# Overlap of the second layer's weight product and final layer norm with the tail of its edge aggregation, with new homes for the product sums and the result ring

A Trainium2 kernel in raw Bass, reviewed for correctness before it was run.

## The reference

~~~python
import numpy as np
import jax
import jax.numpy as jnp
def _softmax(x, axis=-1):
    return jax.nn.softmax(x, axis=axis)
def _gelu(x):
    return jax.nn.gelu(x, approximate=True)
def _silu(x):
    return jax.nn.silu(x)
def _sigmoid(x):
    return jax.nn.sigmoid(x)
def _layernorm(x, axis=-1, eps=1e-05):
    m = jnp.mean(x, axis=axis, keepdims=True)
    v = jnp.var(x, axis=axis, keepdims=True)
    return (x - m) / jnp.sqrt(v + eps)
def _scatter_add(tgt, idx, src, axis=0):
    return tgt.at[idx].add(src)
def _segment_sum(src, seg, n):
    return jax.ops.segment_sum(src, seg, n)
kernel_name = 'mk_gnn_resnorm_d2_gnn_r8_118ed0'
def setup_inputs(seed: int=0):
    np.random.seed(seed)
    _w = jnp.asarray
    def _rec_inputs():
        import jax
        import jax.numpy as jnp
        _gk = jax.random.key(seed)
        x = -0.0002117 + 1 * jax.random.normal(jax.random.fold_in(_gk, 1), (6250, 256), jnp.float32)
        _s = jax.random.randint(jax.random.fold_in(_gk, 2), (50000,), 0, 6250, jnp.int32)
        _d = jax.random.randint(jax.random.fold_in(_gk, 3), (50000,), 0, 6250, jnp.int32)
        _loop = jnp.arange(6250, dtype=jnp.int32)
        src = jnp.concatenate([_s, _d, _loop])
        dst = jnp.concatenate([_d, _s, _loop])
        _o = jnp.argsort(dst, stable=True)
        src = src[_o]
        dst = dst[_o]
        edge_weight = jax.random.uniform(jax.random.fold_in(_gk, 13), (106250,), jnp.float32, 0.0, 0.999998)
        edge_weight_n2 = jax.random.uniform(jax.random.fold_in(_gk, 14), (106250,), jnp.float32, 0.0, 0.999998)
        return (x, src, dst, edge_weight, edge_weight_n2)
    x, src, dst, edge_weight, edge_weight_n2 = _rec_inputs()
    def _L0_gnn_setup():
        import jax, jax.numpy as jnp
        import numpy as np
        N_NODES = 12500
        N_EDGES = 100000
        DIM = 256
        EPS = 1e-05
        key = jax.random.key(seed)
        ks = jax.random.split(key, 12)
        H = DIM
        s = 1.0 / np.sqrt(H)
        s2 = 1.0 / np.sqrt(2 * H)
        return {'feat': jax.random.normal(ks[0], (N_NODES, DIM), dtype=jnp.float32), 'src': jax.random.randint(ks[1], (N_EDGES,), 0, N_NODES, dtype=jnp.int32), 'dst': jax.random.randint(ks[2], (N_EDGES,), 0, N_NODES, dtype=jnp.int32), 'iw': jax.random.uniform(ks[3], (N_EDGES,), dtype=jnp.float32), 'ow': jax.random.uniform(ks[4], (N_EDGES,), dtype=jnp.float32), 'gamma': jnp.ones((DIM,), jnp.float32), 'beta': jnp.zeros((DIM,), jnp.float32), 'W_in': jax.random.uniform(ks[5], (H, H), jnp.float32, -s, s), 'b_in': jax.random.uniform(ks[6], (H,), jnp.float32, -s, s), 'W_out': jax.random.uniform(ks[7], (H, H), jnp.float32, -s, s), 'b_out': jax.random.uniform(ks[8], (H,), jnp.float32, -s, s), 'W_x2i': jax.random.uniform(ks[9], (2 * H, 2 * H), jnp.float32, -s2, s2), 'b_x2i': jax.random.uniform(ks[10], (2 * H,), jnp.float32, -s2, s2), 'W_h2h': jax.random.uniform(ks[11], (H, 2 * H), jnp.float32, -s, s)}
    _L0_gnn_all = _L0_gnn_setup()
    _L0_gnn_in = {k: v for k, v in _L0_gnn_all.items() if k in ('gamma', 'beta', 'W_in', 'b_in', 'W_out', 'b_out', 'W_x2i', 'b_x2i', 'W_h2h')}
    del _L0_gnn_all
    def _L1_gnn_setup():
        import jax, jax.numpy as jnp
        import numpy as np
        N = 12500
        E = 400000
        F_IN = 256
        F_OUT = 256
        def _spmm(edge_index, edge_weight, x, n):
            dst, src = (edge_index[0], edge_index[1])
            msg = edge_weight[:, None] * x[src]
            return jax.ops.segment_sum(msg, dst, num_segments=n)
        key = jax.random.key(seed)
        k1, k2, k3, k4, k5 = jax.random.split(key, 5)
        feature = jax.random.normal(k1, (N, F_IN), dtype=jnp.float32)
        edge_index = jax.random.randint(k2, (2, E), 0, N)
        edge_weight = jax.random.uniform(k3, (E,), dtype=jnp.float32)
        stdv = 1.0 / np.sqrt(F_OUT)
        weight = jax.random.uniform(k4, (F_IN, F_OUT), dtype=jnp.float32, minval=-stdv, maxval=stdv)
        bias = jax.random.uniform(k5, (F_OUT,), dtype=jnp.float32, minval=-stdv, maxval=stdv)
        return {'feature': feature, 'edge_weight': edge_weight, 'weight': weight, 'bias': bias, 'edge_index': edge_index, 'mode': 2}
    _L1_gnn_all = _L1_gnn_setup()
    _L1_gnn_in = {k: v for k, v in _L1_gnn_all.items() if k in ('weight', 'bias')}
    del _L1_gnn_all
    return {'x': x, 'src': src, 'dst': dst, 'edge_weight': edge_weight, 'edge_weight_n2': edge_weight_n2, 'L0_gnn_gamma': _L0_gnn_in['gamma'], 'L0_gnn_beta': _L0_gnn_in['beta'], 'L0_gnn_W_in': _L0_gnn_in['W_in'], 'L0_gnn_b_in': _L0_gnn_in['b_in'], 'L0_gnn_W_out': _L0_gnn_in['W_out'], 'L0_gnn_b_out': _L0_gnn_in['b_out'], 'L0_gnn_W_x2i': _L0_gnn_in['W_x2i'], 'L0_gnn_b_x2i': _L0_gnn_in['b_x2i'], 'L0_gnn_W_h2h': _L0_gnn_in['W_h2h'], 'L1_gnn_weight': _L1_gnn_in['weight'], 'L1_gnn_bias': _L1_gnn_in['bias']}
def reference(x, src, dst, edge_weight, edge_weight_n2, L0_gnn_gamma, L0_gnn_beta, L0_gnn_W_in, L0_gnn_b_in, L0_gnn_W_out, L0_gnn_b_out, L0_gnn_W_x2i, L0_gnn_b_x2i, L0_gnn_W_h2h, L1_gnn_weight, L1_gnn_bias):
    import jax
    import jax.numpy as jnp
    def _L0_gnn_ref(feat, src, dst, iw, ow, gamma, beta, W_in, b_in, W_out, b_out, W_x2i, b_x2i, W_h2h):
        import jax, jax.numpy as jnp
        import numpy as np
        N_NODES = 12500
        N_EDGES = 100000
        DIM = 256
        EPS = 1e-05
        N = feat.shape[0]
        num_steps = 1
        mean = jnp.mean(feat, axis=0)
        var = jnp.var(feat, axis=0)
        h = (feat - mean) * jax.lax.rsqrt(var + EPS) * gamma + beta
        for _ in range(num_steps):
            feat_in = h @ W_in + b_in
            feat_out = h @ W_out + b_out
            a_in = jax.ops.segment_sum(feat_in[src] * iw[:, None], dst, num_segments=N)
            a_out = jax.ops.segment_sum(feat_out[dst] * ow[:, None], src, num_segments=N)
            a = jnp.concatenate((a_in, a_out), axis=1)
            xi = a @ W_x2i + b_x2i
            hh = h @ W_h2h
            i_i, i_n = jnp.split(xi, 2, axis=1)
            h_i, h_n = jnp.split(hh, 2, axis=1)
            input_gate = jax.nn.sigmoid(i_i + h_i)
            new_gate = jnp.tanh(i_n + h_n)
            h = new_gate + input_gate * (h - new_gate)
        return h
    def _L1_gnn_ref(feature, edge_weight, weight, bias, edge_index, mode):
        import jax, jax.numpy as jnp
        import numpy as np
        N = 12500
        E = 400000
        F_IN = 256
        F_OUT = 256
        def _spmm(edge_index, edge_weight, x, n):
            dst, src = (edge_index[0], edge_index[1])
            msg = edge_weight[:, None] * x[src]
            return jax.ops.segment_sum(msg, dst, num_segments=n)
        if mode in (1, 2):
            feature = feature - jnp.mean(feature, axis=0, keepdims=True)
        if mode == 2:
            std = jnp.std(feature, axis=0, ddof=1) + 0.0001
            feature = feature / std
        support = _spmm(edge_index, edge_weight, feature, feature.shape[0])
        output = support @ weight
        return output + bias
    edge_index = jnp.stack([src, dst])
    x = _layernorm(x + _L0_gnn_ref(x, src, dst, edge_weight, edge_weight_n2, L0_gnn_gamma, L0_gnn_beta, L0_gnn_W_in, L0_gnn_b_in, L0_gnn_W_out, L0_gnn_b_out, L0_gnn_W_x2i, L0_gnn_b_x2i, L0_gnn_W_h2h), axis=-1)
    x = _layernorm(x + _L1_gnn_ref(x, edge_weight, L1_gnn_weight, L1_gnn_bias, edge_index, 2), axis=-1)
    return x
_drawn_inputs = setup_inputs
def setup_inputs(seed=0):
    import zlib
    import numpy as np
    out = dict(_drawn_inputs(seed))
    spreads = {'L0_gnn_gamma': (1.0, 0.2), 'L0_gnn_beta': (0.0, 0.1)}
    factors = {'L0_gnn_b_x2i': 8.0}
    for name, (base, spread) in spreads.items():
        noise = np.random.default_rng([zlib.crc32(name.encode()), seed]).standard_normal(out[name].shape)
        drawn = base * np.exp(spread * noise) if base else spread * noise
        out[name] = jnp.asarray(drawn.astype(out[name].dtype))
    for name, factor in factors.items():
        out[name] = (out[name] * factor).astype(out[name].dtype)
    return out
~~~

## The kernel before

This version passed the check below.

Parts that the change does not touch are left out, as marked.

~~~python
import concourse.bass as bass
import concourse.mybir as mybir
from contextlib import ExitStack
P = 128
N, D, E = 6250, 256, 106250
NT = -(-N // P)
NTP = NT + 1
FULL = N // P
TAIL = N - FULL * P
CPG = 4
GE = CPG * P
NG = -(-(E // GE + NT) // 8) * 8
NG_PLAIN = -(-(-(-E // GE)) // 8) * 8
NC = NG * CPG
NM = NG_PLAIN * CPG
NX = NC - NM
UR = 256
NU = E // UR + NT
RW = 4
SUMS = 258
MW = 260
MROWS = NU * UR + NG * GE - E
SPAN = 6
SPANS = FULL // SPAN
FIRST = 20
GATES = 3
RING = 4
LAST_ROWS = 11
LAST_HOTS = 6
LAST_SUMS = 3
NCH = -(-(E // P + NT) // (4 * CPG)) * 4 * CPG
DEST_BITS = 10
EPS = 1e-5
F32 = mybir.dt.float32
I32 = mybir.dt.int32
ALU = mybir.AluOpType
ACT = mybir.ActivationFunctionType
AX = mybir.AxisListType
class Chain:
    def __init__(self, engine, semaphore, base=0):
        self.engine, self.semaphore, self.base, self.n = engine, semaphore, base, 0
    def __call__(self, instruction):
        instruction.then_inc(self.semaphore, 1)
        self.n += 1
        self.engine.wait_ge(self.semaphore, self.base + self.n)
def need(engine, semaphore, value):
    if not isinstance(value, int) or value > 0:
        engine.wait_ge(semaphore, value)
def is_tile(t):
    return not isinstance(t, int) or 0 <= t < NT
def over_tiles(engine, step, after=0, lag=1, turn=2):
    peeled = -(-lag // turn)
    for t in range(turn * peeled):
        step(t, t % turn)
    with engine.Fori(peeled, FULL // turn) as i:
        for s in range(turn):
            step(turn * i + s, s)
    for t in range(FULL, FULL + 1 + after):
        step(t, t % turn)
def gnn_program(nc, x, src, dst, edge_weight, edge_weight_n2, gamma, beta, w_in, b_in, w_out, b_out,
                w_x2i, b_x2i, w_h2h, w_l1, b_l1, out):
    ctx = ExitStack()
    with ctx:
        def sb(name, shape, dt=F32):
            return ctx.enter_context(nc.sbuf_tensor(name, shape, dt))
        def dram(name, shape, dt=F32):
            return nc.dram_tensor(name, shape, dt, kind="Internal").ap()
        class Semaphores(dict):
            def __missing__(self, name):
                self[name] = ctx.enter_context(nc.semaphore(name))
                return self[name]
        S = Semaphores()
        const_rows = dram("const_rows", [2, 2 * D])
# ... lines 74 to 78 left out
        gate_rows = dram("gate_rows", [NT * P, 3 * D])
        node_a = sb("node_a", [P, NTP, D])
        node_c = sb("node_c", [P, NTP, MW])
        X_AT = RING * CPG * MW + 2 * NC
        work = sb("work", [P, X_AT + 4160])
        def area(at, shape, dt=F32):
            n = 1
            for d in shape:
# ... lines 87 to 90 left out
            elif len(shape) == 3:
                v = v.rearrange("p (a b c) -> p a b c", b=shape[1], c=shape[2])
            return v if dt == F32 else v.bitcast(dt)
        flat_c = node_c[:, :, :].rearrange("p t d -> p (t d)")
        def part_c(k, n=1):
            return flat_c[:, k * NC:(k + n) * NC]
        win, mask, scan, rank, half_win, half_unit, upper_half, win_b = (part_c(k) for k in range(8))
        mask_i, scan_i = mask.bitcast(I32), scan.bitcast(I32)
# ... lines 99 to 108 left out
        slot, src_id = slot_f.bitcast(I32), src_f.bitcast(I32)
        raw_si, raw_di = area(0, [NC], I32), area(NC, [NC], I32)
        raw_place = slot_f
        raw = [area(2 * NC, [NC]), half_unit, area(X_AT - 2 * NC, [NC]), area(X_AT - NC, [NC])]
        carried = columns[:, 4 * D + 3 * NC:4 * D + 7 * NC].rearrange("p (c k) -> p c k", k=RW)
        back = columns[:, 0:4 * NU].rearrange("p (c k) -> p c k", k=2)
        wx = sb("wx", [P, 4, 2 * D])
        wh = sb("wh", [P, 2, 2 * D])
        back_id = wh[:, :, :].rearrange("p k n -> p (k n)").bitcast(I32)[:, 0:2 * NU]
        w1 = sb("w1", [P, 2, D])
        gamma_b, beta_b, b1_b = sb("gamma_b", [P, D]), sb("beta_b", [P, D]), sb("b1_b", [P, D])
        bias_b = sb("bias_b", [P, 4 * D])
# ... lines 121 to 145 left out
        low_two = sb("low_two", [1, NG // 2], I32)
        four_wins = sb("four_wins", [1, NU // 4], I32)
        wins_f = part_c(11)[0:1, P:P + NU // 4]
        pair_row = sb("pair_row", [1, NU // 2], I32)
        fill_row, flat_row = sb("fill_row", [1, NTP], I32), sb("flat_row", [1, 1], I32)
        zeros = sb("zeros", [P, 1, MW])
        stage = sb("stage", [P, RING, CPG], I32)
        bn6, mv, rstd = sb("bn6", [P, 2, 6]), sb("mv", [P, 4, 2]), sb("rstd", [P, 4, 1])
        mv_all, rstd_all = kept[:, 0:2 * NT].rearrange("p (t k) -> p t k", k=2), kept[:, 2 * NT:3 * NT]
        big = area(0, [RING, CPG, MW])
        hot_at = RING * CPG * MW
        hot = area(hot_at, [2, CPG, P])
        hot_b = [area(hot_at + 1024 + k * GE, [CPG, P]) for k in range(2)] + [v.rearrange("p (a b) -> p a b", b=P) for v in (bio_b, bx_b)]
        hot_w = area(hot_at + 1024, [2, CPG, P])
        hot_ahead = area(hot_at + 4928, [GE])
        tab = area(hot_at + 2048, [2, D])
        place_b = area(hot_at + 2560, [2, GE])
        extra = hot_at + 3584
        cx, cg, ct = (area(extra + a, [n]) for a, n in ((0, D), (D, 3 * D), (4 * D, D)))
        pair = area(hot_at + 2048, [RING, 4, MW])
        gates_in = columns[:, 8 * D:8 * D + GATES * 4 * D].rearrange("p (k n) -> p k n", k=GATES)
        ub, gb = area(2048, [2, 2 * D]), area(3072, [2, 2 * D])
        st = area(hot_at, [2, 4, P])
        node_rows = area(hot_at + 2048, [2, D])
        result = area(0, [2 * RING, D])
        xn, hn = area(hot_at + 1024, [2, D]), area(hot_at + 1536, [2, D])
        shifted = area(hot_at + 1024, [2, 2 * D])
        mean_t = area(hot_at + 2048, [2, P])
        last_hot = [hot[:, k, :, :] for k in range(2)] + [area(hot_at + 2304 + k * GE, [CPG, P]) for k in range(LAST_HOTS - 2)]
        last_rows = [big[:, k, :, 0:D] for k in range(RING)] + [area(hot_at + 2304 + (LAST_HOTS - 2) * GE, [CPG, D])] + [
            columns[:, 4 * NU + k * CPG * D:4 * NU + (k + 1) * CPG * D].rearrange("p (j d) -> p j d", d=D)
            for k in range(LAST_ROWS - RING - 1)]
        xs, xt = area(X_AT, [RING, 2 * D]), area(X_AT + 3904, [D])
        shift_t, bio_t, w_t = area(X_AT + 2048, [2, P]), area(X_AT + 2304, [4, P]), area(X_AT + 2880, [8, P])
        const_row = xs[0:1, 2:4, :]
        in_sums = node_a[:, :, :].rearrange("p t d -> p (t d)").rearrange("p (k n) -> p k n", k=2)
        low_tiles = NTP // 2
        in_w_row = flat_c[0:1, low_tiles * MW:low_tiles * MW + NTP * P]
        in_w = sb("in_w", [P, NT])
        neg_mean = in_w
        const_b = area(0, [2, 2 * D])
        def hot_flat(h):
            return hot[:, h, :, :].rearrange("p a b -> p (a b)")
        def halves(v):
            return v.rearrange("p (k n) -> p k n", k=2)
        def bank(name, n=1):
            return ctx.enter_context(nc.psum_tensor(name, [P, n * 2 * D], F32))
        banks23, banks67 = bank("ps23", 2), bank("ps67", 2)
        ps = [bank("ps0"), bank("ps1")] + [banks23[:, k * 2 * D:(k + 1) * 2 * D] for k in range(2)] + [bank("ps4"), bank("ps5")]
# ... lines 195 to 197 left out
        def tile_of(table, t, d=D):
            return table[:, bass.ds(t, 1), 0:d].rearrange("p o d -> p (o d)")
        def row_view(v):
            return v.rearrange("(o n) -> o n", o=1)
        edges = ((src, raw_si, "ends_loaded"), (dst, raw_di, "ends_loaded"),
                 (edge_weight, raw[2], "weight_loaded"), (edge_weight_n2, raw[3], "weight_loaded"))
        PLAIN, ALL = NG_PLAIN // RING, NG // RING
        PAIRS = NU // 2
        def pairs_of(g):
            done = [(n * PAIRS + RING * (PLAIN - FIRST) - 1) // (RING * (PLAIN - FIRST)) for n in (g - RING * FIRST, g + 1 - RING * FIRST)]
            return list(range(max(done[0], 0), min(done[1], PAIRS)))
        PACKED = NTP // 2
        LOW_BITS, WIN_BITS = 13, 6
        RANKED = 14
        CLEARED = 2 * NTP // 5
        BASES_T = 5
        LAST = NCH // CPG
        LAST_TURNS = LAST // RING
        LOADS_W = 11 * 16
        STATS = FULL // 2 + 1
        SUMMED = FULL // (2 * RING)
        SQUARED = SUMMED + 1 + FULL // 4
        SHIFTS = SQUARED + 5
        XPAIRS = FULL // 2
        X_SHIFT = 1 + XPAIRS // RING
        PREP = RANKED
        BATCHES = -(-NT // RING)
        def batch(b):
            return range(b * RING, min((b + 1) * RING, NT))
        block = ctx.enter_context(nc.Block())
        @block.sync
        def _(sp):
            sp.wait_ge(S["pads_set"], 1)
            full2 = (E - P * GE) // GE
            even = full2 // 16 * 16
            for a, to, loaded in edges:
                v = to.rearrange("p (h q) -> p h q", h=2)
                rows = a[0:(P + full2) * GE].rearrange("(g q) -> g q", q=GE)
                sp.dma_start(v[:, 0, :], rows[0:P, :]).then_inc(S[loaded], 16)
                sp.dma_start(v[0:even, 1, :], rows[P:P + even, :]).then_inc(S[loaded], 16)
            sp.wait_ge(S["flagged"], 1)
            general = nc.sync.value_load(flag[0:1, 0:1], min_val=0, max_val=1)
            with sp.If(general):
                sp.wait_ge(S["re_empty"], 1)
                for g in range(NG // 16):
                    sp.dma_start(records[g * 16 * GE:(g + 1) * 16 * GE, :].rearrange("(p q) k -> p (q k)", p=P),
                                 rec[:, 0:16 * GE // P, :].rearrange("p q k -> p (q k)")).then_inc(S["re_cleared"], 16)
                sp.wait_ge(S["re_put"], 16 * NC)
                rv = records.rearrange("(h g q) k -> h g (q k)", h=2, q=GE)
                for hh in range(2):
                    sp.dma_start(reload[:, hh, :, :].rearrange("p q k -> p (q k)"), rv[hh]).then_inc(S["re_loaded"], 16)
            sp.wait_ge(S["lows"], 1)
# ... lines 250 to 284 left out
            def out_turn(i, first=False):
                for s in range(RING):
                    out_loads(RING * i + s, s)
                    if first and s == 1:
                        sp.wait_ge(S["slots_ready"], 1)
                        sp.dma_start(in_w_row.rearrange("p (k d) -> p k d", d=D),
                                     zeros[0:1, :, 0:D].broadcast_to([1, NTP * P // D, D])).then_inc(S["row_cleared"], 16)
                    if s == 2 and is_tile(i):
                        sp.wait_ge(S["c_h"], i + 1)
                        sp.wait_ge(S["c_turned"], i + 1)
                        if isinstance(i, int) and i + 1 == FULL:
                            sp.dma_start(cx[0:TAIL, :], x[FULL * P:N, :]).then_inc(S["cx_loaded"], 16)
                        elif is_tile(i + 1):
                            sp.dma_start(cx, x[bass.ds((i + 1) * P, P), :]).then_inc(S["cx_loaded"], 16)
                    if s == 3 and is_tile(i):
                        sp.wait_ge(S["c_sum"], i + 1)
                        sp.dma_start(gate_rows[bass.ds(i * P, P), :], cg).then_inc(S["c_stored"], 16)
# ... lines 302 to 326 left out
            def gates_load(t, s):
                need(sp, S["gate_sums"], t - GATES + 1)
                need(sp, S["xn_made"], t - GATES + 1)
                sp.dma_start(gates_in[:, s, 0:3 * D], gate_rows[bass.ds(t * P, P), :]).then_inc(S[f"gates_load{s}"], 16)
                if isinstance(t, int) and t == FULL:
                    sp.dma_start(gates_in[0:TAIL, s, 3 * D:4 * D], x[FULL * P:N, :]).then_inc(S[f"gates_load{s}"], 16)
                else:
# ... lines 334 to 338 left out
            def x1_store(k, n=SPAN):
                sp.wait_ge(S["x1_made"], k * SPAN + n)
                sp.dma_start(x1_table[bass.ds(k * (SPAN * P), n * P), :].rearrange("(t p) d -> p t d", p=P),
                             node_c[:, bass.ds(k * SPAN, n), 0:D]).then_inc(S["x1_stored"], 16)
            for t in range(3 * SPAN):
                gates_load(t, t % GATES)
# ... lines 345 to 354 left out
            sp.sem_inc(S["x1_ready"], 1)
            for b in range(BATCHES):
                t, r = b * RING, b % 2 * RING
                sp.wait_ge(S["result"], b + 1)
                if b < BATCHES - 1:
                    sp.dma_start(out[t * P:(t + RING) * P, :].rearrange("(t p) d -> p t d", p=P),
                                 result[:, r:r + RING, :]).then_inc(S[f"result_stored{b % 2}"], 16)
                else:
                    for lo, hi in ((0, TAIL // 16 * 16), (TAIL // 16 * 16, TAIL)):
                        sp.dma_start(out[t * P + lo:t * P + hi, :], result[lo:hi, r, :]).then_inc(S[f"result_stored{b % 2}"], 16)
            sp.wait_ge(S["result_stored0"], 16 * (BATCHES // 2 + 2))
            sp.wait_ge(S["result_stored1"], 16 * (BATCHES // 2))
            sp.wait_ge(S["zero_rows"], 16 * NTP)
        @block.gpsimd
        def _(pool):
# ... lines 370 to 425 left out
            def x_and_new(t, s):
# ... lines 427 to 437 left out
                pool.sem_inc(S["may"], 1)
                nc.gpsimd.tensor_tensor(y, y, xn[:, s % 2, :], ALU.add).then_inc(S["e_y"], 1)
            over_tiles(pool, x_and_new, turn=SPAN)
            pool.wait_ge(S["x1_ready"], 1)
# ... lines 442 to 454 left out
        def _(act):
# ... lines 456 to 594 left out
            def gates_step(t, s):
                r = 1 - s
                if is_tile(t):
                    need(act, S["e_turned"], t - 1)
                    act.sem_inc(S["may"], 1)
                    nc.scalar.activation(node_rows[:, s, :], tile_of(node_c, t), ACT.Copy).then_inc(S["e_rows"], 1)
                if is_tile(t - 1):
                    need(act, S["e_mm"], t - 2)
# ... lines 603 to 639 left out
            def last_deviation(b):
                act.wait_ge(S["e_mv"], NT + batch(b)[-1] + 1)
                act.sem_inc(S["may"], 1)
                ts = slice(batch(b)[0], batch(b)[-1] + 1)
                nc.scalar.activation(rstd_all[:, ts], mv_all[:, ts, 1], ACT.Sqrt, bias=eps_c[:, :]).then_inc(S["l_dev"], 1)
            def last_normalise(b):
                act.wait_ge(S["l_rstd"], b + 1)
                need(act, S[f"result_stored{b % 2}"], b // 2 * 16)
                act.sem_inc(S["may"], 1)
                for t in batch(b):
                    last = nc.scalar.activation(result[:, t % (2 * RING), :], node_c[:, t, 0:D], ACT.Identity,
                                                bias=neg_mean[:, t:t + 1], scale=rstd_all[:, t:t + 1])
                last.then_inc(S["result"], 1)
            for b in range(BATCHES):
                last_deviation(b)
                last_normalise(b)
        @block.tensor
        def _(pe):
# ... lines 658 to 710 left out
            def x_sum(i, s):
                pe.wait_ge(S[f"xs_loaded{s}"], 16 * i)
                nc.tensor.matmul(ps[0][:, :], ones[:, :], xs[:, s, :], start=isinstance(i, int) and s == 0, stop=False).then_inc(S["x_used"], 1)
            def x_square_sum(i, s):
                pe.wait_ge(S["x_sq"], RING * (i - X_SHIFT) + s - 1)
# ... lines 716 to 775 left out
            def constants_and_in():
                pe.wait_ge(S["prep_out"], 2)
                for c in range(2):
                    for m in range(2):
                        nc.tensor.matmul(ps[2 * c][:, :], bio_t[:, 2 * c + m, :], wx[:, 2 * c + m, :], start=m == 0, stop=m == 1)
                weight_products(0)
            def weights_out():
# ... lines 783 to 800 left out
            def out_turn(i, tiles, first=False):
                for s in range(RING):
                    g, h = RING * i + s, s % 2
                    if not (first and s < 2):
                        out_mm(g, h)
                    if s % 2:
# ... lines 807 to 809 left out
                        for k in range(2):
# ... lines 811 to 813 left out
                            last.then_inc(S["w_mm"], 1)
                    if s == 0 and tiles:
                        pe.wait_ge(S["cx_loaded"], (i + 1) * 16)
                        need(pe, S["c_out"], i)
                        for k in range(2):
                            last = nc.tensor.transpose(ps[6][:, k * P:(k + 1) * P], cx[:, k * P:(k + 1) * P], ident[:, :])
                        last.then_inc(S["c_turned"], 1)
                    if s == 1 and tiles:
                        pe.wait_ge(S["c_out"], i + 1)
                        need(pe, S["c_sum"], i)
# ... lines 824 to 856 left out
            def gates_step(t, s):
# ... lines 858 to 863 left out
                if is_tile(t - 1):
# ... lines 865 to 867 left out
                    for k in range(4):
                        last = nc.tensor.matmul(ps[b][:, :], st[:, r, k, :], wx[:, k, :], start=k == 0, stop=k == 3)
                    last.then_inc(S["e_mm"], 1)
            over_tiles(pe, gates_step, 1, turn=SPAN)
            def x1_sums(i, s):
                pe.wait_ge(S["x1_made"], NT)
                t = 2 * (RING * i + s)
                nc.tensor.matmul(ps[6][:, :], ones[:, :], node_c[:, t:t + 2, 0:D], start=t == 0, stop=False)
            def last_x1_sum():
                nc.tensor.matmul(ps[6][:, 0:D], ones[0:TAIL, :], node_c[0:TAIL, FULL, 0:D], start=False, stop=True).then_inc(S["x1_sum"], 1)
            def pair_sum(k, s, first=False):
                pe.wait_ge(S["x1_sq"], k + 1)
                nc.tensor.matmul(ps[7][:, :], ones[:, :], shifted[:, s, :], start=first, stop=False).then_inc(S["x1_sq_used"], 1)
            def last_pair_sum(k, s):
                pe.wait_ge(S["x1_sq"], k + 1)
                nc.tensor.matmul(ps[7][:, 0:D], ones[0:TAIL, :], shifted[0:TAIL, s, 0:D], start=False, stop=True).then_inc(S["x1_sq_used"], 1)
            def second_turn(i, after=None):
                for s in range(RING):
                    g = RING * i + s
                    k, h = g % LAST_ROWS, g % LAST_HOTS
                    pe.wait_ge(S[f"second_rows{k}"], (g // LAST_ROWS + 1) * 16 * CPG)
                    pe.wait_ge(S["second_hot"], g + 1)
                    need(pe, S["second_added"], g - LAST_SUMS + 1)
                    for j in range(CPG):
                        for d in range(2):
# ... lines 893 to 897 left out
            for i in range(SUMMED):
                second_turn(i, x1_sums)
            last_x1_sum()
            second_turn(SUMMED)
            def pairs(i, s):
                if s % 2:
                    pair_sum(2 * (i - SUMMED - 1) + s // 2, s // 2, first=isinstance(i, int) and i == SUMMED + 1 and s == 1)
            second_turn(SUMMED + 1, pairs)
            for i in range(SUMMED + 2, SQUARED):
                second_turn(i, pairs)
            second_turn(SQUARED)
            last_pair_sum(STATS - 1, 0)
            second_turn(SQUARED + 1)
            second_turn(SQUARED + 2)
            pe.wait_ge(S["d_var"], 3)
            for k in range(2):
                nc.tensor.transpose(ps[6][:, k * P:(k + 1) * P], mean_b[:, k * P:(k + 1) * P], ident[:, :])
                last = nc.tensor.transpose(ps[7][:, k * P:(k + 1) * P], scale_b[:, k * P:(k + 1) * P], ident[:, :])
            last.then_inc(S["d_turned"], 1)
            second_turn(SQUARED + 3)
            pe.wait_ge(S["w1_scaled"], 1)
            for k in range(2):
                last = nc.tensor.matmul(ps[7][:, 0:D], mean_t[:, k, :], w1[:, k, :], start=k == 0, stop=k == 1)
            last.then_inc(S["shift_mm"], 1)
            for i in range(SQUARED + 4, LAST_TURNS):
                second_turn(i)
            pe.wait_ge(S["second_done"], 1)
            for t in range(NT):
                if t >= 8:
                    pe.wait_ge(S["e_y"], NT + t - 7)
                for k in range(2):
                    last = nc.tensor.matmul(ps[t % 8][:, 0:D], node_a[:, t, k * P:(k + 1) * P], w1[:, k, :], start=k == 0, stop=k == 1)
                last.then_inc(S["e_mm"], 1)
        @block.vector
        def _(dve):
            link = Chain(dve, S["dve_chain"])
            V = nc.vector
            V.memset(raw_si[:, GE:2 * GE], NT * P)
            V.memset(raw_di[:, GE:2 * GE], N - 1)
            V.memset(raw[2][:, GE:2 * GE], 0.0)
            V.memset(raw[3][:, GE:2 * GE], 0.0)
            link(V.memset(xs[0:1, 0, 0:1], 0.0))
            dve.sem_inc(S["pads_set"], 1)
            V.memset(rest_cnt[:, :], 0.0)
            link(V.memset(rest_code, 0.0))
            V.memset(node_a[:, 0:CLEARED, :], 0.0).then_inc(S["sums_cleared"], 1)
            dve.wait_ge(S["ends_loaded"], 16 * 8)
            link(V.tensor_copy(raw[1], raw_di))
            def mean_of(to, sums, n=N):
                link(V.tensor_scalar(to[:, :], sums[:, 0:D], 1.0 / n, None, ALU.mult))
                link(V.scalar_tensor_tensor(to[:, :], sums[:, D:2 * D], 1.0 / n, to[:, :], ALU.mult, ALU.add))
            def by_half(v):
                return v.rearrange("p (h q) -> p h q", h=2)
            def low_high():
                V.tensor_reduce(dlow[:, :], by_half(raw[1]), AX.X, ALU.min)
                link(V.tensor_reduce(dhigh[:, :], by_half(raw[1]), AX.X, ALU.max))
            low_high()
# ... lines 955 to 958 left out
            dve.wait_ge(S["widest"], 2)
            link(V.tensor_scalar(flag[0:1, 0:1], ps[6][0:1, 0:1], 1.0, None, ALU.min))
            dve.sem_inc(S["flagged"], 1)
            general = V.value_load(flag[0:1, 0:1], min_val=0, max_val=1)
# ... lines 963 to 1065 left out
            dve.wait_ge(S["columns_copied"], 2)
            link(V.tensor_scalar(src_id, win_b, float(N - 1), None, ALU.min))
            for s in range(RING):
                stage_in(s, s)
            low_high()
            link(V.tensor_scalar(dlow[:, :], dlow[:, :], float(N - P), None, ALU.min))
            link(V.tensor_copy(dlowi[:, :], dlow[:, :]))
            for hh in range(2):
# ... lines 1074 to 1214 left out
            RANKS_X = 3 * (X_SHIFT - 1)
# ... lines 1216 to 1373 left out
            for i in range(n):
                V.memset(node_c[:, i * low_tiles // n:(i + 1) * low_tiles // n, :], 0.0).then_inc(S["sums_zeroed"], 1)
                out_turn(NT + i, False)
            add_weights(PLAIN - 1, 2)
# ... lines 1378 to 1449 left out
            V.tensor_copy(in_w[:, :], ps[6][:, 0:NT])
            V.memset(node_c[:, low_tiles:NTP, :], 0.0).then_inc(S["sums_zeroed"], 1)
            dve.wait_ge(S["sums_zeroed"], n + 1)
            for g in range(RING * FIRST, NG_PLAIN):
# ... lines 1454 to 1468 left out
            def stats(y, t, s):
                dve.wait_ge(S["e_y"], t + 1)
                need(dve, S["e_mv"], t - 1)
                dve.sem_inc(S["may"], 1)
                V.bn_stats(bn6[:, s, :], y).then_inc(S["e_bn"], 1)
            def mean_var(t, s):
                dve.wait_ge(S["e_bn"], t + 1)
                need(dve, S["mv_kept"], t - 1)
                dve.sem_inc(S["may"], 1)
                V.bn_aggr(mv[:, s, :], bn6[:, s, :]).then_inc(S["e_mv"], 1)
            def gates_step(t, s):
                r = 1 - s
                if is_tile(t - 1):
                    chain = Chain(dve, S["u_chain"], 2 * (t - 1))
                    dve.wait_ge(S["e_mm"], t)
                    need(dve, S["gates_made"], t - 2)
                    dve.sem_inc(S["may"], 1)
                    u = ps[2 + ((now[0][1] if now[0] else t) - 1) % 3][:, :]
                    chain(V.scalar_tensor_tensor(u, const_b[:, 0, :], in_w[:, bass.ds(t - 1, 1)], u, ALU.mult, ALU.add))
                    chain(V.scalar_tensor_tensor(u, const_b[:, 1, :], node_c[:, bass.ds(t - 1, 1), D], u, ALU.mult, ALU.add))
                    b = (now[0][1] - 1 if now[0] else t - 1) % GATES
                    dve.wait_ge(S[f"gates_load{b}"], gates_loads(t))
                    V.tensor_tensor(ub[:, r, :], u, gates_in[:, b, 0:2 * D], ALU.add).then_inc(S["gate_sums"], 1)
                if is_tile(t - 4):
                    stats(tile_of(node_c, t - 4), t - 4, s)
                if is_tile(t - 5):
                    dve.wait_ge(S["e_mv"], t - 4)
                    V.tensor_scalar(mv_all[:, bass.ds(t - 5, 1), :].rearrange("p a d -> p (a d)"), mv[:, r, :], 0.0, None,
                                    ALU.add).then_inc(S["mv_kept"], 1)
                if is_tile(t - 4):
                    mean_var(t - 4, s)
            def gates_loads(t):
                if isinstance(t, int):
                    return 32 * ((t - 1) // GATES + 1)
                i, s = now[0]
                return 32 * (SPAN // GATES * i + (s - 1) // GATES + 1)
            def normalise(t):
                V.tensor_scalar(tile_of(node_c, t), tile_of(node_c, t), mv_all[:, bass.ds(t, 1), 0], rstd_all[:, bass.ds(t, 1)],
                                ALU.subtract, ALU.mult).then_inc(S["x1_made"], 1)
            def inverse(k, n=SPAN):
                dve.wait_ge(S["y_dev"], k + 1)
                dve.sem_inc(S["may"], 1)
                r = rstd_all[:, bass.ds(k * SPAN, n)]
                V.reciprocal(r, r).then_inc(S["y_rstd"], 1)
            def kept(n):
                dve.wait_ge(S["mv_kept"], n)
# ... lines 1515 to 1560 left out
            def shift_pair(k, s):
                need(dve, S["x1_sq_used"], k - 1)
                mean = mean_b[:, :].rearrange("p (o d) -> p o d", o=1).broadcast_to([P, 2, D])
                V.tensor_tensor(shifted[:, s, :].rearrange("p (t d) -> p t d", t=2), node_c[:, bass.ds(2 * k, 2), 0:D], mean,
                                ALU.subtract).then_inc(S["x1_shifted"], 1)
            def shift_last(k, s):
                dve.wait_ge(S["x1_sq_used"], k - 1)
                V.tensor_tensor(shifted[0:TAIL, s, 0:D], node_c[0:TAIL, FULL, 0:D], mean_b[0:TAIL, :],
                                ALU.subtract).then_inc(S["x1_shifted"], 1)
            def variance():
# ... lines 1571 to 1573 left out
            def inverse_deviation():
                dve.wait_ge(S["d_var"], 2)
                link(V.tensor_scalar(scale_b[:, :], scale_b[:, :], 1e-4, None, ALU.add))
                link(V.reciprocal(scale_b[:, :], scale_b[:, :]))
                dve.sem_inc(S["d_var"], 1)
            def scale_weights():
                dve.wait_ge(S["d_turned"], 1)
                V.tensor_scalar(mean_t, halves(ps[6][:, 0:D]), -1.0, None, ALU.mult)
                link(V.tensor_copy(dev[:, :], ps[7][:, 0:D].rearrange("p (k n) -> p k n", k=2)[:, :, 0]))
                for k in range(2):
                    last = V.tensor_scalar(w1[:, k, :], w1[:, k, :], dev[:, k:k + 1], None, ALU.mult)
                link(last)
                dve.sem_inc(S["w1_scaled"], 1)
            def keep_shift():
                dve.wait_ge(S["shift_mm"], 1)
                link(V.tensor_copy(mean_b[:, :], ps[7][:, 0:D]))
            def add_shift(t, n):
                bias = b1_b[:, :].rearrange("p (o d) -> p o d", o=1).broadcast_to([P, n, D])
                o = node_c[:, bass.ds(t, n), 0:D]
                V.tensor_tensor(o, o, bias, ALU.add).then_inc(S["x1_biased"], 1)
                dve.wait_ge(S["x1_biased"], 3 * (t // 2 if isinstance(t, int) else now[0] - SHIFTS) + 1)
                for u in range(n):
                    o = tile_of(node_c, t + u)
                    V.scalar_tensor_tensor(o, mean_b[:, :], node_c[:, bass.ds(t + u, 1), D + 1], o, ALU.mult, ALU.add).then_inc(S["x1_biased"], 1)
            def hot_second(g):
                need(dve, S["second_mm"], g - LAST_HOTS + 1)
                for j in range(CPG):
                    last = V.tensor_scalar(last_hot[g % LAST_HOTS][:, j, :], iota[:, :], back[:, g * CPG + j:g * CPG + j + 1, 1],
                                           back[:, g * CPG + j:g * CPG + j + 1, 0], ALU.is_equal, ALU.mult)
                last.then_inc(S["second_hot"], 1)
            def add_second(g, wins):
                dve.wait_ge(S["second_mm"], g + 1)
                for k, w in enumerate(wins):
                    need(dve, S["second_adds"], g * CPG + k)
                    last = V.tensor_tensor(tile_of(node_a, w), tile_of(node_a, w),
                                           ps[2 * (g % LAST_SUMS) + k // 2][:, (k % 2) * D:(k % 2 + 1) * D], ALU.add)
                    last.then_inc(S["second_adds"], 1)
                dve.wait_ge(S["second_adds"], (g + 1) * CPG)
                dve.sem_inc(S["second_added"], 1)
            def second_turn(i):
                for g in range(RING * i, RING * (i + 1)):
                    if g + LAST_HOTS - 1 < LAST:
                        hot_second(g + LAST_HOTS - 1)
                    add_second(g, windows(g, range(CPG), chunk_wins))
            dve.wait_ge(S["back_kept"], 2 * PAIRS)
            for g in range(LAST_HOTS - 1):
                hot_second(g)
            dve.wait_ge(S["in_cleared"], NT)
            link(V.memset(in_sums[:, :, NT * P:NTP * P], 0.0))
            second_turn(0)
            for i in range(1, SUMMED + 1):
                second_turn(i)
            x1_mean()
            for k in range(2):
                shift_pair(k, k)
            second_turn(SUMMED + 1)
            for i in range(SUMMED + 2, SQUARED):
                for s in range(2):
                    shift_pair(2 * (i - SUMMED - 1) + s, s)
                second_turn(i)
            shift_last(STATS - 1, 0)
            second_turn(SQUARED)
            variance()
            second_turn(SQUARED + 1)
            inverse_deviation()
            second_turn(SQUARED + 2)
            scale_weights()
            second_turn(SQUARED + 3)
            keep_shift()
            second_turn(SQUARED + 4)
            for i in range(SHIFTS, SHIFTS + FULL // 2):
                now[0] = i
                add_shift(2 * (i - SHIFTS), 2)
                second_turn(i)
            add_shift(FULL, 1)
            for i in range(SHIFTS + FULL // 2, LAST_TURNS - 1):
                second_turn(i)
            second_turn(LAST_TURNS - 1)
            dve.wait_ge(S["x1_biased"], 3 * (FULL // 2) + 2)
            dve.sem_inc(S["second_done"], 1)
            def last_scale(b):
                ts = slice(batch(b)[0], batch(b)[-1] + 1)
                dve.wait_ge(S["l_dev"], b + 1)
                dve.sem_inc(S["may"], 1)
                link(V.reciprocal(rstd_all[:, ts], rstd_all[:, ts]))
                V.scalar_tensor_tensor(neg_mean[:, ts], mv_all[:, ts, 0], -1.0, rstd_all[:, ts], ALU.mult, ALU.mult).then_inc(S["l_rstd"], 1)
            for t in range(NT + 5):
                if t < NT:
                    dve.wait_ge(S["e_mm"], NT + t + 1)
                    V.tensor_tensor(node_c[:, t, 0:D], node_c[:, t, 0:D], ps[t % 8][:, 0:D], ALU.add).then_inc(S["e_y"], 1)
                if 0 <= t - 1 < NT:
                    dve.wait_ge(S["e_y"], NT + t)
                    dve.wait_ge(S["e_mv"], NT + t - 2)
                    V.bn_stats(bn6[:, (t - 1) % 2, :], node_c[:, t - 1, 0:D]).then_inc(S["e_bn"], 1)
                if 0 <= t - 2 < NT:
                    dve.wait_ge(S["e_bn"], NT + t - 1)
                    dve.sem_inc(S["may"], 1)
                    V.bn_aggr(mv_all[:, t - 2, :], bn6[:, (t - 2) % 2, :]).then_inc(S["e_mv"], 1)
                if t >= 7 and t % RING == 3 and t < NT + 3:
                    last_scale(t // RING - 1)
                if t == NT + 4:
                    last_scale(BATCHES - 1)
_INS = ["x", "src", "dst", "edge_weight", "edge_weight_n2", "L0_gnn_gamma", "L0_gnn_beta", "L0_gnn_W_in",
        "L0_gnn_b_in", "L0_gnn_W_out", "L0_gnn_b_out", "L0_gnn_W_x2i", "L0_gnn_b_x2i", "L0_gnn_W_h2h",
        "L1_gnn_weight", "L1_gnn_bias"]
def kernel(**inputs):
    import numpy as _np
    import concourse.bacc as _bacc
    from concourse import mybir as _mybir
    from concourse.bass_utils import run_bass_kernel_spmd as _run
    nc = _bacc.Bacc("TRN2", target_bir_lowering=False, num_devices=1)
    arrays, args = {}, []
    for name in _INS:
        a = _np.ascontiguousarray(inputs[name])
        arrays[f"in_{name}"] = a
        args.append(nc.dram_tensor(f"in_{name}", a.shape, _mybir.dt.from_np(a.dtype), kind="ExternalInput").ap())
    args.append(nc.dram_tensor("out_0", (N, D), _mybir.dt.float32, kind="ExternalOutput").ap())
    gnn_program(nc, *args)
    r = _run(nc, [arrays], core_ids=[0])
    return r.results[0]["out_0"]
~~~

## The change

The last stage used to wait until all 220 aggregation groups were added, and only then multiplied each node tile by `w1` and normalised it. The new version starts tile t as soon as no later chunk can belong to it, by the bound `whole_by(t) = (E // P + t) // CPG`. The tensor engine issues the product two groups after that bound, and the vector engine consumes it three groups after. The product sums move to the two banks the aggregation leaves free, and `result` moves into `wx`, which is idle by then, so the output can be written while gathered rows are still in flight.

~~~diff
--- before.py
+++ after.py
@@ -29,8 +29,9 @@
 LAST_HOTS = 6
 LAST_SUMS = 3
 NCH = -(-(E // P + NT) // (4 * CPG)) * 4 * CPG
 DEST_BITS = 10
+FIRST_END = E // P
 EPS = 1e-5
 F32 = mybir.dt.float32
 I32 = mybir.dt.int32
 ALU = mybir.AluOpType
@@ -166,9 +167,9 @@
         gates_in = columns[:, 8 * D:8 * D + GATES * 4 * D].rearrange("p (k n) -> p k n", k=GATES)
         ub, gb = area(2048, [2, 2 * D]), area(3072, [2, 2 * D])
         st = area(hot_at, [2, 4, P])
         node_rows = area(hot_at + 2048, [2, D])
-        result = area(0, [2 * RING, D])
+        result = wx[:, :, :].rearrange("p k (u d) -> p (k u) d", d=D)
         xn, hn = area(hot_at + 1024, [2, D]), area(hot_at + 1536, [2, D])
         shifted = area(hot_at + 1024, [2, 2 * D])
         mean_t = area(hot_at + 2048, [2, P])
         last_hot = [hot[:, k, :, :] for k in range(2)] + [area(hot_at + 2304 + k * GE, [CPG, P]) for k in range(LAST_HOTS - 2)]
@@ -221,8 +222,14 @@
         XPAIRS = FULL // 2
         X_SHIFT = 1 + XPAIRS // RING
         PREP = RANKED
         BATCHES = -(-NT // RING)
+        def final_sum(t):
+            return ps[6 + t % 4 // 2][:, t % 2 * D:(t % 2 + 1) * D]
+        def whole_by(t):
+            return (FIRST_END + t) // CPG
+        def finals_of(g, lag):
+            return [t for t in range(NT) if min(whole_by(t) + lag, LAST) == g]
         def batch(b):
             return range(b * RING, min((b + 1) * RING, NT))
         block = ctx.enter_context(nc.Block())
         @block.sync
@@ -918,17 +925,22 @@
             pe.wait_ge(S["w1_scaled"], 1)
             for k in range(2):
                 last = nc.tensor.matmul(ps[7][:, 0:D], mean_t[:, k, :], w1[:, k, :], start=k == 0, stop=k == 1)
             last.then_inc(S["shift_mm"], 1)
+            def final(t):
+                pe.wait_ge(S["second_added"], whole_by(t) + 1)
+                if t >= 4:
+                    pe.wait_ge(S["e_y"], NT + t - 3)
+                for k in range(2):
+                    last = nc.tensor.matmul(final_sum(t), node_a[:, t, k * P:(k + 1) * P], w1[:, k, :], start=k == 0, stop=k == 1)
+                last.then_inc(S["e_mm"], 1)
+            def finals(i, s):
+                for t in finals_of(RING * i + s, 2):
+                    final(t)
             for i in range(SQUARED + 4, LAST_TURNS):
-                second_turn(i)
-            pe.wait_ge(S["second_done"], 1)
-            for t in range(NT):
-                if t >= 8:
-                    pe.wait_ge(S["e_y"], NT + t - 7)
-                for k in range(2):
-                    last = nc.tensor.matmul(ps[t % 8][:, 0:D], node_a[:, t, k * P:(k + 1) * P], w1[:, k, :], start=k == 0, stop=k == 1)
-                last.then_inc(S["e_mm"], 1)
+                second_turn(i, finals)
+            for t in finals_of(LAST, 2):
+                final(t)
         @block.vector
         def _(dve):
             link = Chain(dve, S["dve_chain"])
             V = nc.vector
@@ -1594,8 +1606,30 @@
                 dve.wait_ge(S["x1_biased"], 3 * (t // 2 if isinstance(t, int) else now[0] - SHIFTS) + 1)
                 for u in range(n):
                     o = tile_of(node_c, t + u)
                     V.scalar_tensor_tensor(o, mean_b[:, :], node_c[:, bass.ds(t + u, 1), D + 1], o, ALU.mult, ALU.add).then_inc(S["x1_biased"], 1)
+            def last_scale(b):
+                ts = slice(batch(b)[0], batch(b)[-1] + 1)
+                dve.wait_ge(S["l_dev"], b + 1)
+                dve.sem_inc(S["may"], 1)
+                link(V.reciprocal(rstd_all[:, ts], rstd_all[:, ts]))
+                V.scalar_tensor_tensor(neg_mean[:, ts], mv_all[:, ts, 0], -1.0, rstd_all[:, ts], ALU.mult, ALU.mult).then_inc(S["l_rstd"], 1)
+            def final(t):
+                if t < NT:
+                    dve.wait_ge(S["e_mm"], NT + t + 1)
+                    V.tensor_tensor(node_c[:, t, 0:D], node_c[:, t, 0:D], final_sum(t), ALU.add).then_inc(S["e_y"], 1)
+                if 0 <= t - 1 < NT:
+                    dve.wait_ge(S["e_y"], NT + t)
+                    dve.wait_ge(S["e_mv"], NT + t - 2)
+                    V.bn_stats(bn6[:, (t - 1) % 2, :], node_c[:, t - 1, 0:D]).then_inc(S["e_bn"], 1)
+                if 0 <= t - 2 < NT:
+                    dve.wait_ge(S["e_bn"], NT + t - 1)
+                    dve.sem_inc(S["may"], 1)
+                    V.bn_aggr(mv_all[:, t - 2, :], bn6[:, (t - 2) % 2, :]).then_inc(S["e_mv"], 1)
+                if t >= 7 and t % RING == 3 and t < NT + 3:
+                    last_scale(t // RING - 1)
+                if t == NT + 4:
+                    last_scale(BATCHES - 1)
             def hot_second(g):
                 need(dve, S["second_mm"], g - LAST_HOTS + 1)
                 for j in range(CPG):
                     last = V.tensor_scalar(last_hot[g % LAST_HOTS][:, j, :], iota[:, :], back[:, g * CPG + j:g * CPG + j + 1, 1],
@@ -1611,8 +1645,10 @@
                 dve.wait_ge(S["second_adds"], (g + 1) * CPG)
                 dve.sem_inc(S["second_added"], 1)
             def second_turn(i):
                 for g in range(RING * i, RING * (i + 1)):
+                    for t in finals_of(g, 3):
+                        final(t)
                     if g + LAST_HOTS - 1 < LAST:
                         hot_second(g + LAST_HOTS - 1)
                     add_second(g, windows(g, range(CPG), chunk_wins))
             dve.wait_ge(S["back_kept"], 2 * PAIRS)
@@ -1645,35 +1681,13 @@
                 now[0] = i
                 add_shift(2 * (i - SHIFTS), 2)
                 second_turn(i)
             add_shift(FULL, 1)
-            for i in range(SHIFTS + FULL // 2, LAST_TURNS - 1):
+            dve.wait_ge(S["x1_biased"], 3 * (FULL // 2) + 2)
+            for i in range(SHIFTS + FULL // 2, LAST_TURNS):
                 second_turn(i)
-            second_turn(LAST_TURNS - 1)
-            dve.wait_ge(S["x1_biased"], 3 * (FULL // 2) + 2)
-            dve.sem_inc(S["second_done"], 1)
-            def last_scale(b):
-                ts = slice(batch(b)[0], batch(b)[-1] + 1)
-                dve.wait_ge(S["l_dev"], b + 1)
-                dve.sem_inc(S["may"], 1)
-                link(V.reciprocal(rstd_all[:, ts], rstd_all[:, ts]))
-                V.scalar_tensor_tensor(neg_mean[:, ts], mv_all[:, ts, 0], -1.0, rstd_all[:, ts], ALU.mult, ALU.mult).then_inc(S["l_rstd"], 1)
-            for t in range(NT + 5):
-                if t < NT:
-                    dve.wait_ge(S["e_mm"], NT + t + 1)
-                    V.tensor_tensor(node_c[:, t, 0:D], node_c[:, t, 0:D], ps[t % 8][:, 0:D], ALU.add).then_inc(S["e_y"], 1)
-                if 0 <= t - 1 < NT:
-                    dve.wait_ge(S["e_y"], NT + t)
-                    dve.wait_ge(S["e_mv"], NT + t - 2)
-                    V.bn_stats(bn6[:, (t - 1) % 2, :], node_c[:, t - 1, 0:D]).then_inc(S["e_bn"], 1)
-                if 0 <= t - 2 < NT:
-                    dve.wait_ge(S["e_bn"], NT + t - 1)
-                    dve.sem_inc(S["may"], 1)
-                    V.bn_aggr(mv_all[:, t - 2, :], bn6[:, (t - 2) % 2, :]).then_inc(S["e_mv"], 1)
-                if t >= 7 and t % RING == 3 and t < NT + 3:
-                    last_scale(t // RING - 1)
-                if t == NT + 4:
-                    last_scale(BATCHES - 1)
+            for t in finals_of(LAST, 3) + list(range(NT, NT + 5)):
+                final(t)
 _INS = ["x", "src", "dst", "edge_weight", "edge_weight_n2", "L0_gnn_gamma", "L0_gnn_beta", "L0_gnn_W_in",
         "L0_gnn_b_in", "L0_gnn_W_out", "L0_gnn_b_out", "L0_gnn_W_x2i", "L0_gnn_b_x2i", "L0_gnn_W_h2h",
         "L1_gnn_weight", "L1_gnn_bias"]
 def kernel(**inputs):
~~~

## The check

The check is the build for the chip, then a run in the instruction-level simulator with its race detector on. The run must end, and the outputs must be finite and agree with the reference within bounds. The ways it can end:

A. it passes
B. a data race: two accesses to the same memory (SBUF, PSUM or DRAM) that nothing orders, a PSUM bank conflict among them
C. a semaphore race: a wait that different increments can meet, or an increment or clear that is not ordered with a wait and can change what the wait sees
D. deadlock or hang: instructions wait on each other for ever, whether the build finds the cycle, the simulator stops, or the run times out
E. NaN or inf turns up in an output or on the way
F. wrong values: finite, but they differ from the reference by more than the check allows
G. a read of memory that was never written or still holds another tile's data, or an access out of bounds
H. the build refuses the kernel: no space, an operand or instruction that the hardware rules do not allow, or a check of the builder such as low-precision accumulation
I. the chip stops the program with an error

## The review, before the run

**Constants.** NT = 49, FULL = 48, NCH = 880, LAST = 220, LAST_TURNS = 55, FIRST_END = 830. `whole_by` runs from 207 (t = 0, 1) through 208 (t = 2..5) to 219 (t = 46..48).

**Is tile t complete at `whole_by(t)`?** If each tile takes ceil(count/128) chunks in tile order, tiles 0..t take at most floor((106250 + 127(t+1))/128) chunks. That is at most 831 + t, so the last index is at most 830 + t. The bound holds for any distribution. Pad chunks must target tile 49. The pad source `NT * P` and the NTP-sized table suggest this, but the code computing `chunk_wins` is not shown.

**node_a.** The vector engine writes it in `add_second`. The tensor engine reads it after `pe.wait_ge(S["second_added"], whole_by(t) + 1)`, and `second_added` rises only after that group's adds are waited for. Later adds go to other tiles.

**Coverage and deadlock.**
- Tensor engine: tiles 0..41 inside groups 209..219, then 42..48 after the loop.
- Vector engine: tiles 0..37 inside groups 210..219, then 38..48 and the drain steps 49..53. Each step occurs once.
- At tensor group 210, `final(5)` needs tile 1, which the vector engine adds at the start of its group 210. That requires only the group-209 matmuls and `final(1)`, both issued earlier.
- The same holds at the end: `final(42)` needs tile 38, whose product is issued at group 219. There is no cycle.
- `last_scale(b)` comes at least two steps after the last `bn_aggr` it needs, as before.

**Semaphores.** `e_mm`, `e_y`, `e_mv`, `l_dev` and `l_rstd` keep their totals. `x1_biased` reaches 3·24 + 2 = 74 and is waited for before turn 48; the first `final` runs in turn 52. The removed `second_done` has no other visible user.

**result in wx.** The shape [P, 4, 512] becomes [P, 8, 256]. The last visible read of `wx` is in the gate matmuls, long before and ordered through `e_mm`. The old home overlapped `big`. `neg_mean` shares the tensor `in_w`, not `wx`. `kept`, behind `mv_all`, is declared out of view.

**PSUM banks 6 and 7: least trusted.** Aggregation uses `ps[2 * (g % LAST_SUMS) + k // 2]`, banks 0..5, so 6 and 7 are free. Their earlier readers (`scale_weights`, `keep_shift`) finish long before. A `start` clears written-bits for the whole bank but leaves the finished neighbour's data, so values survive.

The new ring is `ps[6 + t % 4 // 2][:, t % 2 * D:(t % 2 + 1) * D]`: four half-bank slots in two banks. The guard `pe.wait_ge(S["e_y"], NT + t - 3)` only says tile t−4 was read, which protects the half and not the bank.

- The vector engine reads tile 4 from the low half of bank 6 after `e_mm >= NT + 5`. The tensor engine goes straight on to `final(5)`, writing the high half of bank 6. It waits only for `e_y >= NT + 2`, meaning tile 1. Nothing orders that write with the tile-4 read.
- `final(4)` waits only for tile 0's add, while the read of tile 1 in bank 6's other half may still be running.
- Pairs (0,1) and (2,3) have the same gap.

The overlap is likely in time too. Four products are issued back to back, and at even t the `final_sum(t)` read is released by the matmul just before the next write to the same bank. All 128 partitions take part, so no quadrant separates them.

The Trainium skill's page "PSUM — Partial Sum Buffer" states that two engines on one bank and quadrant collide even at disjoint columns, and that guarding must be by bank. The old code gave each tile its own bank (`ps[t % 8]`) with a wait for tile t−8. The aggregation also frees whole banks through `second_added`. The new ring breaks that discipline.

**Numerics.** Same operands and same order per tile; no change.

Chances: A 0.25, B 0.63, C 0.02, D 0.03, E 0.01, F 0.03, G 0.01, H 0.01, I 0.01.

Forecast: B

## The result

The version failed with a data race.

~~~text
PsumBankConflict: PSUM bank conflict (core 0): DVE READ(ps67) and the earlier PE WRITE(ps67) both use PSUM bank 2, partitions 0-31, and nothing orders them: the earlier instruction is PE instruction #6664 and engine DVE is only synchronized with PE instructions through #6662. Two engines may not access one 2048-byte PSUM bank within the same 32-partition quadrant at the same time, reads included and whether or not their bytes overlap (here partitions 0-127 on PE and 0-127 on DVE): the bank is one single-ported RAM per partition and the hardware does not arbitrate. On trn2 the NEFF runs to completion and NRT reports TRAINIUM_NC_ERROR_TYPE_PSUM_COLLISION (NRT_EXEC_COMPLETED_WITH_ERR, code 1004), a colliding read can return corrupted data and a colliding Activation or DVE write is mostly dropped; measured for every pairing of a PE write, an Activation read or write and a DVE read or write in one block, clean across quadrants and across banks. Order the two with a semaphore wait, or put them on different banks. (neuron-cc's scheduler fences such pairs, in a pass concourse does not run; Tile serializes the accesses to each PSUM bank.)
Prior Instruction I-24944 :  PE Matmult out=[dt.float32@ps67_set+256:[[1024, 128], [1, 256]]] in=[dt.float32@w1_set+256:[[512, 128], [1, 256]], dt.float32@node_a_set+384:[[12800, 128], [1, 128]]] start_tensor_calc=False stop_tensor_calc=True tile_size=(128, 128) tile_position=(0, 0)  update:S[e_mm]++1
Current Instruction I-52848 : DVE TensorTensor wait:S[e_mm]>=50 out=[dt.float32@node_c_set:[[13000, 128], [1, 256]]] in=[dt.float32@node_c_set:[[13000, 128], [1, 256]], dt.float32@ps67_set:[[1024, 128], [1, 256]]] op=AluOpType.add  update:S[e_y]++1
~~~

## The repair

A later version passed the same check. Against the failing version:

~~~diff
--- before.py
+++ after.py
@@ -218,19 +218,19 @@
         STATS = FULL // 2 + 1
         SUMMED = FULL // (2 * RING)
         SQUARED = SUMMED + 1 + FULL // 4
         SHIFTS = SQUARED + 5
         XPAIRS = FULL // 2
         X_SHIFT = 1 + XPAIRS // RING
         PREP = RANKED
         BATCHES = -(-NT // RING)
         def final_sum(t):
-            return ps[6 + t % 4 // 2][:, t % 2 * D:(t % 2 + 1) * D]
+            return ps[6 + t // 2 % 2][:, t % 2 * D:(t % 2 + 1) * D]
         def whole_by(t):
             return (FIRST_END + t) // CPG
         def finals_of(g, lag):
             return [t for t in range(NT) if min(whole_by(t) + lag, LAST) == g]
         def batch(b):
             return range(b * RING, min((b + 1) * RING, NT))
         block = ctx.enter_context(nc.Block())
         @block.sync
         def _(sp):
@@ -922,20 +922,20 @@
                 last = nc.tensor.transpose(ps[7][:, k * P:(k + 1) * P], scale_b[:, k * P:(k + 1) * P], ident[:, :])
             last.then_inc(S["d_turned"], 1)
             second_turn(SQUARED + 3)
             pe.wait_ge(S["w1_scaled"], 1)
             for k in range(2):
                 last = nc.tensor.matmul(ps[7][:, 0:D], mean_t[:, k, :], w1[:, k, :], start=k == 0, stop=k == 1)
             last.then_inc(S["shift_mm"], 1)
             def final(t):
                 pe.wait_ge(S["second_added"], whole_by(t) + 1)
-                if t >= 4:
-                    pe.wait_ge(S["e_y"], NT + t - 3)
+                if t >= 4 and t % 2 == 0:
+                    pe.wait_ge(S["e_y"], NT + t - 2)
                 for k in range(2):
                     last = nc.tensor.matmul(final_sum(t), node_a[:, t, k * P:(k + 1) * P], w1[:, k, :], start=k == 0, stop=k == 1)
                 last.then_inc(S["e_mm"], 1)
             def finals(i, s):
                 for t in finals_of(RING * i + s, 2):
                     final(t)
             for i in range(SQUARED + 4, LAST_TURNS):
                 second_turn(i, finals)
             for t in finals_of(LAST, 2):
@@ -1609,19 +1609,19 @@
                     V.scalar_tensor_tensor(o, mean_b[:, :], node_c[:, bass.ds(t + u, 1), D + 1], o, ALU.mult, ALU.add).then_inc(S["x1_biased"], 1)
             def last_scale(b):
                 ts = slice(batch(b)[0], batch(b)[-1] + 1)
                 dve.wait_ge(S["l_dev"], b + 1)
                 dve.sem_inc(S["may"], 1)
                 link(V.reciprocal(rstd_all[:, ts], rstd_all[:, ts]))
                 V.scalar_tensor_tensor(neg_mean[:, ts], mv_all[:, ts, 0], -1.0, rstd_all[:, ts], ALU.mult, ALU.mult).then_inc(S["l_rstd"], 1)
             def final(t):
                 if t < NT:
-                    dve.wait_ge(S["e_mm"], NT + t + 1)
+                    dve.wait_ge(S["e_mm"], NT + min(t // 2 * 2 + 2, NT))
                     V.tensor_tensor(node_c[:, t, 0:D], node_c[:, t, 0:D], final_sum(t), ALU.add).then_inc(S["e_y"], 1)
                 if 0 <= t - 1 < NT:
                     dve.wait_ge(S["e_y"], NT + t)
                     dve.wait_ge(S["e_mv"], NT + t - 2)
                     V.bn_stats(bn6[:, (t - 1) % 2, :], node_c[:, t - 1, 0:D]).then_inc(S["e_bn"], 1)
                 if 0 <= t - 2 < NT:
                     dve.wait_ge(S["e_bn"], NT + t - 1)
                     dve.sem_inc(S["may"], 1)
                     V.bn_aggr(mv_all[:, t - 2, :], bn6[:, (t - 2) % 2, :]).then_inc(S["e_mv"], 1)
~~~

## Which parts matter

Each of these was run through the same check:

- only the part of the repair at lines 227 to 227 (from `return ps[6 + t % 4 // 2][:, t % 2 * D:(t % 2 + 1) * D]`) of the failing version: failed with a data race, as before
- only the part of the repair at lines 931 to 932 (from `if t >= 4:`) of the failing version: failed with a data race, as before
- only the part of the repair at lines 1618 to 1618 (from `dve.wait_ge(S["e_mm"], NT + t + 1)`) of the failing version: failed with a data race ("PsumBankConflict: PSUM bank conflict (core 0): PE WRITE(ps67) and the earlier DVE READ(ps67) both use PSUM bank 2, partitions 0-31, and nothing orders them: the earlier instruction is DVE instruction #5032 and engine PE is only synchronized with DVE instructions through #5031. Two engines may not access one 2048-byte PSUM bank within the same 32-partition quadrant at the same time, reads included and whether or not their bytes overlap (here partitions 0-127 on DVE and 0-127 on PE): the bank is one single-ported RAM per partition and the hardware does not")
- the repair without its part at lines 227 to 227 (from `return ps[6 + t % 4 // 2][:, t % 2 * D:(t % 2 + 1) * D]`) of the failing version: passed the check
- the repair without its part at lines 931 to 932 (from `if t >= 4:`) of the failing version: failed with a data race ("PsumBankConflict: PSUM bank conflict (core 0): PE WRITE(ps67) and the earlier DVE READ(ps67) both use PSUM bank 2, partitions 0-31, and nothing orders them: the earlier instruction is DVE instruction #5032 and engine PE is only synchronized with DVE instructions through #5031. Two engines may not access one 2048-byte PSUM bank within the same 32-partition quadrant at the same time, reads included and whether or not their bytes overlap (here partitions 0-127 on DVE and 0-127 on PE): the bank is one single-ported RAM per partition and the hardware does not")
- the repair without its part at lines 1618 to 1618 (from `dve.wait_ge(S["e_mm"], NT + t + 1)`) of the failing version: failed with a data race, as before

## Why

**The fault.** The change stores two tiles' products in each 2 KiB PSUM bank but keeps semaphore waits that protect one tile at a time. In `final_sum`, `return ps[6 + t % 4 // 2][:, t % 2 * D:(t % 2 + 1) * D]` puts tiles 0 and 1 in the two halves of one bank, tiles 2 and 3 in the next, and tile 4 back on the first. A bank is shared by both halves, so a read of one half must be ordered against a write of the other.

**The message.** The vector engine's wait is `dve.wait_ge(S["e_mm"], NT + t + 1)`. The tool prints `wait:S[e_mm]>=50`, and NT = 49, so this is t = 0, reading `ps67_set` at offset 0.

The earlier instruction writes `ps67_set+256` from `node_a_set+384` and `w1_set+256`. Offset 384 is 256 + 128, so this is tile 1 with k = 1, the second matmul of the tensor engine's `final(1)`. Its increment brings `e_mm` to 51.

Both products are issued after group 209, since `whole_by(0)` = `whole_by(1)` = 207 and the lag is 2. A wait for 50 covers `final(0)` only. This matches "only synchronized with PE instructions through #6662", with the two matmuls of `final(1)` as #6663 and #6664.

**The second gap.** The producer waits with `pe.wait_ge(S["e_y"], NT + t - 3)`. For t = 4 that is 50, so only tile 0's add is known to be done. `final(4)` then writes the bank from which the vector engine may still be reading tile 1. With the consumer's line repaired alone, the tool reports this direction: a PE write against an earlier DVE read, where the read is DVE #5032 and the PE is synchronized with DVE only through #5031. That report is cut before its instructions, but two consecutive adds, tiles 0 and 1, fit it.

**The repair.**
- The consumer waits for `NT + min(t // 2 * 2 + 2, NT)`. For tiles 0 and 1 this is 51, so neither is read until both products are in. The `min` serves tile 48, which has no partner: it waits for 98, the final total.
- The producer waits only at even t ≥ 4, for `NT + t - 2`. For t = 4 this is 51, so tiles 0 and 1 have both been read. The odd tile follows its even partner in program order and writes the same bank, so it needs no `e_y` wait of its own.

The two lines hand over whole banks in both directions. They order the accesses by semaphores, so this is a cure and not a silenced check.

It adds no deadlock. 830 + t is even at even t, so both members of a pair have the same `whole_by` and are issued in the same group.

**Which parts count.** Each of the two waits is necessary: leaving out either leaves a race. Together they are enough, because the repair without its part at line 227 passed. That part does nothing. `%` and `//` bind equally from the left, so `t % 4 // 2` and `t // 2 % 2` both give 0, 0, 1, 1.

**What stays open.** The checker reports missing order, not measured overlap. The runs do not show how often the two accesses would really meet. A pure ring of one tile per bank on banks 6 and 7 alone, with matching waits, is not run.

## On a chip

Harm on a chip is possible: the skill page on PSUM says a TensorE write and a VectorE read in one bank and quadrant at the same time raise `PSUM_COLLISION` (status 1004) even at disjoint columns, and that colliding reads mostly return wrong data, which here would go into `node_c` and the output. Whether the accesses meet in a given run depends on timing that nothing shown settles; one candidate is `final(4)`, which tile 0's finished add releases just as the vector engine moves on to tile 1 in the same bank.

## The review in hindsight

The forecast was right. What decided it was treating the new slots as "four half-bank slots in two banks" and asking what each wait protects: the review says the `e_y` guard "protects the half and not the bank".

It worked both directions out with numbers. A consumer that waits only for its own product can read while the next tile is written into the other half. A producer that waits only for tile t−4 can write while tile t−3 is being read.

Its worked example for the first direction was tiles 4 and 5, whereas the tool stopped at tiles 0 and 1. The review named that pair as having the same gap. The second direction, `final(4)` against tile 1, fits what the checker reported once the first was closed.

The runs do not contradict the lines it closed as safe, such as coverage, semaphore totals and `result` in `wx`: the repaired version leaves them unchanged and passes. One remark goes beyond what is shown: "The overlap is likely in time too". Inside the loop the vector engine takes each product one group later than the tensor engine issues it (lag 3 against 2), so its read need not start at the matmul's increment, and no run measured timing.

## What to carry to other kernels

When a change packs more than one result into a PSUM bank, count every wait again by bank. Every read of the bank must be ordered, one way or the other, against every access to it by another engine in the same 32-partition quadrant, even where the columns are disjoint. Check both directions separately: here repairing either wait alone still failed. List the values of a rewritten index expression before counting it as part of a repair; the one here gave the same sequence as before.
